# A change to a kernel

A Trainium2 kernel in raw Bass. Each change is traced through the code before it is run; then its result is given, and at the end why.

## The inputs

From the reference program:

~~~python
kernel_name = 'mk_adj_preln_d1_adj_r2_d8f14c'
_drawn_inputs = setup_inputs
def setup_inputs(seed: int=0):
    np.random.seed(seed)
    _w = jnp.asarray
    def _rec_inputs():
        import jax
        import jax.numpy as jnp
        _gk = jax.random.key(seed)
        x = -0.0005207 + 1.001 * jax.random.normal(jax.random.fold_in(_gk, 1), (4096, 128), jnp.float32)
        _a = jax.random.bernoulli(jax.random.fold_in(_gk, 2), 0.000488281, (4096, 4096))
        _a = jnp.logical_or(_a, jnp.swapaxes(_a, -1, -2))
        _a = jnp.logical_or(_a, jnp.eye(4096, dtype=bool))
        adj = _a.astype(jnp.int32)
        return (x, adj)
    x, adj = _rec_inputs()
    def _L0_gnn_setup():
        import jax, jax.numpy as jnp
        import numpy as np
        N = 4096
        D_IN = 128
        D_OUT = 128
        NEG_INF = -9000000000000000.0
        key = jax.random.key(seed)
        k1, k2, k3, k4 = jax.random.split(key, 4)
        node_features = jax.random.normal(k1, (N, D_IN), dtype=jnp.float32)
        adjacency_matrix = jax.random.randint(k2, (N, N), 0, 2, dtype=jnp.int32)
        W = jax.random.normal(k3, (D_OUT, D_IN), dtype=jnp.float32) / np.sqrt(D_IN)
        b_W = jnp.zeros((D_OUT,), dtype=jnp.float32)
        a_vec = jax.random.normal(k4, (2 * D_OUT,), dtype=jnp.float32) / np.sqrt(2 * D_OUT)
        b_a = jnp.zeros((1,), dtype=jnp.float32)
        return {'node_features': node_features, 'adjacency_matrix': adjacency_matrix, 'W': W, 'b_W': b_W, 'a_vec': a_vec, 'b_a': b_a}
    _L0_gnn_all = _L0_gnn_setup()
    _L0_gnn_in = {k: v for k, v in _L0_gnn_all.items() if k in ('W', 'b_W', 'a_vec', 'b_a')}
    del _L0_gnn_all
    return {'x': x, 'adj': adj, 'L0_gnn_W': _L0_gnn_in['W'], 'L0_gnn_b_W': _L0_gnn_in['b_W'], 'L0_gnn_a_vec': _L0_gnn_in['a_vec'], 'L0_gnn_b_a': _L0_gnn_in['b_a']}
def setup_inputs(seed=0):
    import zlib
    import numpy as np
    out = dict(_drawn_inputs(seed))
    spreads = {'L0_gnn_b_W': (0.0, 0.1)}
    factors = {}
    for name, (base, spread) in spreads.items():
        noise = np.random.default_rng([zlib.crc32(name.encode()), seed]).standard_normal(out[name].shape)
        drawn = base * np.exp(spread * noise) if base else spread * noise
        out[name] = jnp.asarray(drawn.astype(out[name].dtype))
    for name, factor in factors.items():
        out[name] = (out[name] * factor).astype(out[name].dtype)
    return out
~~~

## The kernel

This version passes the check below. Parts that the changes do not touch are left out, as marked.

~~~python
import math
from contextlib import ExitStack
import concourse.bass as bass
from concourse import mybir
P = 128
ALU = mybir.AluOpType
ACT = mybir.ActivationFunctionType
F32 = mybir.dt.float32
I32 = mybir.dt.int32
BF16 = mybir.dt.bfloat16
F16 = mybir.dt.float16
AX_X = mybir.AxisListType.X
AX_XY = mybir.AxisListType.XY
RMAX = bass.bass_isa.ReduceOp.max
LN_EPS = 1e-5
SLOPE = 0.2
NEG_INF = -9e15
LOW_SCALE = 2048.0
SHIFT = 11 * math.log(2.0)
SHIFT_MAX = 2.75
SPREAD_MAX = 12.0
def gat_layer_kernel(nc, x, adj, W, b_W, a_vec, b_a, out):
    N, DIN = x.shape
    DOUT = W.shape[0]
    assert DIN == P and DOUT == P and N % P == 0
    NT = N // P
    NF = DOUT + 1
    BT = 8
    BC = BT * P
    NB = N // BC
    QC = N // 2
    PER = 2
    NIT = NT // PER
    LEAD = 2
    AHEAD = 3
    CT = 4
    NCH = NT // CT
    STEPS = 8
    with ExitStack() as ctx:
        def sb(name, shape, dt):
            return ctx.enter_context(nc.sbuf_tensor(name, shape, dt))
        def sem(name):
            return ctx.enter_context(nc.semaphore(name))
        adj_sb = sb("adj_sb", [P, 2 * PER, QC], I32)
        sgn = sb("sgn", [P, PER, N], BF16)
        code = sb("code", [P, PER, N], BF16)
        t_row = sb("t_row", [P, N], F32)
        ct = sb("ct", [P, 4, BC], F16)
        dt_ = sb("dt_", [P, 4, BC], F16)
        U = sb("U", [P, NT, 2 * NF], F16)
        V = sb("V", [P, NT, 2 * NF], F16)
        H = sb("H", [P, NT, NF], F32)
        x_sb = sb("x_sb", [P, NT, DIN], F32)
        Z = sb("Z", [P, NT, NF], F32)
# ... lines 55 to 58 left out
        WT = sb("WT", [P, DOUT + 2], F32)
# ... lines 60 to 64 left out
        identb = sb("identb", [P, P], BF16)
# ... lines 66 to 73 left out
        negs = sb("negs", [P, NT], F32)
# ... lines 75 to 96 left out
        ps_t = ctx.enter_context(nc.psum_tensor("ps_t", [P, 4, 512], F32))
        ps_a = ctx.enter_context(nc.psum_tensor("ps_a", [P, 4, 512], F32))
        def tbank(i):
            return ps_t[:, i, :].bitcast(BF16)
        s_adj = [sem(f"s_adj{i}") for i in range(2 * PER)]
# ... lines 102 to 121 left out
        s_tr = sem("s_tr")
        s_z = sem("s_z")
        s_ew = sem("s_ew")
        u_low = sem("u_low")
# ... lines 126 to 128 left out
        v_low = sem("v_low")
# ... lines 130 to 140 left out
        sgn_ready = sem("sgn_ready")
        code_ready = sem("code_ready")
        tp_ready = sem("tp_ready")
        d_ready = sem("d_ready")
        c_ready = sem("c_ready")
        mm_done = sem("mm_done")
# ... lines 147 to 166 left out
        g_out = sem("g_out")
        adj_t = adj.rearrange("(g p) n -> p g n", p=P)
        x_t = x.rearrange("(g p) d -> p g d", p=P)
        out_t = out.rearrange("(g p) d -> p g d", p=P)
        def chained(eng, s):
            count = [0]
            def step(ins):
                count[0] += 1
                ins.then_inc(s, 1)
                eng.wait_ge(s, count[0])
            return step
        with nc.Block() as block:
            def rounds(eng, body, first=1):
                for it in range(first):
                    body(it)
                with eng.Fori(first, NIT - 1) as it:
                    body(it)
                body(NIT - 1)
            def past(eng, s, it, per, value):
                if isinstance(it, int):
                    if per * it + value > 0:
                        eng.wait_ge(s, per * it + value)
                else:
                    eng.wait_ge(s, it * per + value)
            def last_round(it):
                return isinstance(it, int) and it == NIT - 1
            def hooked(step, before):
                def body(it):
                    for n in range(PER * NB):
                        if isinstance(it, int) and it == 0 and n in before:
                            before[n]()
                        step(it, n)
                return body
            def finish_step(k, stage):
                return NB * (k + 1) + LEAD + stage
            def finishes(it, n, stages, finish):
                for k in range(PER):
                    for stage in stages:
                        back, at = divmod(finish_step(k, stage), PER * NB)
                        if at == n and not (isinstance(it, int) and it < back):
                            finish(it - back, k, stage)
            def finishes_after(stages, finish):
                for k in range(PER):
                    for stage in stages:
                        if finish_step(k, stage) >= PER * NB:
                            finish(NIT - 1, k, stage)
            @block.sync
            def _(sp):
                def load_x(c):
                    r = slice(2 * c * CT, 2 * (c + 1) * CT)
                    sp.dma_start(x_sb[:, r, :], x_t[:, r, :]).then_inc(s_x[c], 16)
                load_x(0)
                sp.dma_start(Wn[:], W).then_inc(s_w, 16)
                for k in range(2):
                    sp.dma_start(a_sb[:, k:k + 1], a_vec[k * P:(k + 1) * P].rearrange("(p a) -> p a", a=1)
                                 ).then_inc(s_w, 16)
                sp.dma_start(b_col[:], b_W.rearrange("(p a) -> p a", a=1)).then_inc(s_w, 16)
                for c in range(1, NCH // 2):
                    load_x(c)
                sp.dma_start(ba_row[:], b_a.rearrange("(a n) -> a n", a=1).to_broadcast([P, 1])).then_inc(s_b, 16)
                sp.dma_start(b_row[:], b_W.rearrange("(a n) -> a n", a=1).to_broadcast([P, DOUT])).then_inc(s_b, 16)
                for h in range(2 * PER):
                    sp.dma_start(adj_sb[:, h, :],
                                 adj_t[:, h // 2, (h % 2) * QC:(h % 2 + 1) * QC]).then_inc(s_adj[h], 16)
                def load(it):
                    tile = [sp.snap(it * PER + k) if not isinstance(it, int) else it * PER + k for k in range(PER)]
                    for h in range(2 * PER):
                        past(sp, sgn_ready, it, 2 * PER, h + 1 - 2 * PER)
                        sp.dma_start(adj_sb[:, h:h + 1, :],
                                     adj_t[:, bass.ds(tile[h // 2], 1), (h % 2) * QC:(h % 2 + 1) * QC]
                                     ).then_inc(s_adj[h], 16)
                def store(it):
                    first = it * PER if isinstance(it, int) else sp.snap(it * PER)
                    past(sp, res_ready, it, PER, PER)
                    sp.dma_start(out_t[:, bass.ds(first, PER), :],
                                 Z[:, bass.ds(first, PER), 0:DOUT]).then_inc(s_out, 16)
                load(1)
                with sp.Fori(2, NIT) as it:
                    load(it)
                    store(it - 2)
                store(NIT - 2)
                store(NIT - 1)
                sp.wait_ge(s_out, 16 * NIT)
            @block.scalar
            def _(act):
                def signs(it, h):
                    past(act, s_adj[h], it, 16, 16)
                    past(act, code_ready, it, PER * NB, 2 * h + 2 - PER * NB)
                    nc.scalar.activation(sgn[:, h // 2, (h % 2) * QC:(h % 2 + 1) * QC], adj_sb[:, h, :], ACT.Sign,
                                         bias=c_half[:, 0:1]).then_inc(sgn_ready, 1)
                def c_part(it, n):
                    past(act, d_ready, it, PER * NB, n + 1)
                    past(act, mm_done, it, PER * NB, n + 1 - 4)
                    nc.scalar.activation(ct[:, n % 4, :], tbank(n % 4), ACT.Relu,
                                         bias=c_one[:, 0:1]).then_inc(c_ready, 1)
                def finish(it, k, stage):
                    past(act, mm_done, it, PER * NB, NB * (k + 1))
                    past(act, res_ready, it, PER, k + 1 - PER)
                    nc.scalar.activation(fin[:, k, 0, :], ps_a[:, 2 * k, 0:2 * NF], ACT.Copy,
                                         scale=ab[:, 0, bass.ds(it * PER + k, 1)]).then_inc(fin_a, 1)
                def relu_chunk(c):
                    act.wait_ge(s_xT, c + 1)
                    if c >= 2:
                        act.wait_ge(s_h, c - 1)
                    nc.scalar.activation(hT[:, (c % 2) * 512:(c % 2) * 512 + 512], ps_t[:, c % 2, :],
                                         ACT.Relu).then_inc(s_hT, 1)
                def take_chunk(c):
                    act.wait_ge(s_h, c + 1)
                    nc.scalar.activation(t_row[:, c * 512:(c + 1) * 512], ps_t[:, 2 + c % 2, :],
                                         ACT.Identity, bias=cc[:, 1:2]).then_inc(s_tr, 1)
                    act.wait_ge(s_st, c + 1)
                    k = 2 * (c % 2)
                    nc.scalar.activation(
                        H[:, c * CT:(c + 1) * CT, 0:DOUT].rearrange("p (k a) n -> p k a n", k=2),
                        ps_a[:, k:k + 2, 0:2 * (DOUT + 2)].rearrange("p k (a n) -> p k a n", a=2)[:, :, :, 0:DOUT],
                        ACT.Copy).then_inc(s_hs, 1)
                def high(c):
                    act.wait_ge(v_scaled, c + 1)
                    nc.scalar.activation(V[:, c * CT:(c + 1) * CT, 0:NF], vf[:, c % 2], ACT.Copy).then_inc(v_high, 1)
                def low(c):
                    act.wait_ge(v_left, c + 1)
                    nc.scalar.activation(V[:, c * CT:(c + 1) * CT, NF:2 * NF], vd[:, c % 2], ACT.Copy,
                                         scale=LOW_SCALE).then_inc(v_low, 1)
                def std(q):
                    r = slice(2 * CT * q, 2 * CT * (q + 1))
                    act.wait_ge(s_var, q + 1)
                    nc.scalar.activation(rstd[:, 0, r], mv[:, r, 1], ACT.Sqrt, bias=c_eps[:, 0:1]).then_inc(s_std, 1)
                def weights(q):
                    r = slice(2 * CT * q, 2 * CT * (q + 1))
                    if q == 0:
                        act.wait_ge(s_R, 1)
                    act.wait_ge(s_st, 2 * q + 2)
                    nc.scalar.activation(ew[:, 0, r], tcol[:, r], ACT.Exp, bias=tt[:, 2:3]).then_inc(s_ew, 1)
                    nc.scalar.activation(ew[:, 1, r], tcol[:, r], ACT.Exp, bias=tt[:, 3:4],
                                         scale=SLOPE).then_inc(s_ew, 1)
                def row_factors():
                    act.wait_ge(s_z, 2)
                    nc.scalar.activation(ab[:, 0, :], zz[:, 1, :], ACT.Exp)
                    nc.scalar.activation(ab[:, 1, :], zz[:, 3, :], ACT.Exp).then_inc(s_ab, 1)
                act.wait_ge(s_cst, 1)
                std(0)
                act.wait_ge(s_wsq, 1)
                nc.scalar.activation(gg[:, 1:2], gg[:, 0:1], ACT.Sqrt).then_inc(s_wsq, 1)
                relu_chunk(0)
                act.wait_ge(s_was, 3)
                after = {
                    2: [(high, 0)],
                    3: [(weights, 1), (high, 1), (low, 0)],
                    4: [(lambda h: signs(0, h), 0), (high, 2), (low, 1)],
                    5: [(weights, 2), (high, 3), (low, 2)],
                    6: [(lambda h: signs(0, h), 1), (high, 4), (low, 3)],
                    7: [(weights, 3), (lambda h: signs(0, h), 2)],
                }
                for c in range(NCH):
                    if c == 0:
                        std(1)
                    if c + 1 < NCH:
                        relu_chunk(c + 1)
                    take_chunk(c)
                    if c < 2:
                        std(c + 2)
                    if c == 1:
                        weights(0)
                    for piece, at in after.get(c, []):
                        piece(at)
                def split_v(*pieces):
                    for kind, c in pieces:
                        kind(c)
                before = {
                    0: lambda: split_v((high, 5), (low, 4)),
                    1: lambda: split_v((high, 6), (low, 5)),
                    2: lambda: split_v((high, 7), (low, 6), (low, 7)),
                    3: row_factors,
                }
                def step(it, n):
                    if n % 2 == 0:
                        h = n // 2 + AHEAD
                        if h < 2 * PER:
                            signs(it, h)
                        elif not last_round(it):
                            signs(it + 1, h - 2 * PER)
                    c_part(it, n)
                    finishes(it, n, [0], finish)
                rounds(act, hooked(step, before), first=2)
                finishes_after([0], finish)
            @block.vector
            def _(dve):
                step_ = chained(dve, s_dve)
                def codes(it, n):
                    past(dve, sgn_ready, it, 2 * PER, n // 2 + 1)
                    past(dve, tp_ready, it, PER * NB, n + 1 - PER * NB)
                    r = slice((n % NB) * BC, (n % NB + 1) * BC)
                    nc.vector.scalar_tensor_tensor(code[:, n // NB, r], t_row[:, r],
                                                   negs[:, bass.ds(it * PER + n // NB, 1)],
                                                   sgn[:, n // NB, r], ALU.is_gt, ALU.add).then_inc(code_ready, 1)
                def d_part(it, n):
                    past(dve, tp_ready, it, PER * NB, n + 1)
                    past(dve, mm_done, it, PER * NB, n + 1 - 4)
                    nc.vector.tensor_scalar(dt_[:, n % 4, :], tbank(n % 4), 1.0, None,
                                            ALU.is_equal).then_inc(d_ready, 1)
                def finish(it, k, stage):
                    g = bass.ds(it * PER + k, 1)
                    if stage == 1:
                        past(dve, fin_a, it, PER, k + 1)
                        nc.vector.scalar_tensor_tensor(fin[:, k, 1, :], ps_a[:, 2 * k + 1, 0:2 * NF],
                                                       ab[:, 1, g], fin[:, k, 0, :],
                                                       ALU.mult, ALU.add).then_inc(fin_b, 1)
                    elif stage == 2:
                        past(dve, fin_b, it, PER, k + 1)
                        nc.vector.scalar_tensor_tensor(den[:, g], fin[:, k, 1, 2 * NF - 1:2 * NF], 1.0 / LOW_SCALE,
                                                       fin[:, k, 1, DOUT:NF], ALU.mult, ALU.add).then_inc(s_den, 1)
                    elif stage == 3:
                        past(dve, s_den, it, PER, k + 1)
                        nc.vector.reciprocal(rden[:, g], den[:, g]).then_inc(s_rden, 1)
                    else:
                        past(dve, s_rden, it, PER, k + 1)
                        nc.vector.tensor_scalar(rg[:, g], rden[:, g], gg[:, 3:4], None,
                                                ALU.mult).then_inc(s_rg, 1)
                def statistics(q):
                    dve.wait_ge(s_x[q], 16)
                    for g in range(2 * CT * q, 2 * CT * (q + 1)):
                        last = nc.vector.bn_stats(stats[:, g, :], x_sb[:, g, :])
                    step_(last)
                    for g in range(2 * CT * q, 2 * CT * (q + 1)):
                        last = nc.vector.bn_aggr(mv[:, g, :], stats[:, g, :])
                    last.then_inc(s_var, 1)
                def inverse(q):
                    r = slice(2 * CT * q, 2 * CT * (q + 1))
                    dve.wait_ge(s_std, q + 1)
                    step_(nc.vector.reciprocal(rstd[:, 1, r], rstd[:, 0, r]))
                def normalise(c):
                    for g in range(c * CT, (c + 1) * CT):
                        last = nc.vector.tensor_scalar(Z[:, g, 0:DIN], x_sb[:, g, :], mv[:, g, 0:1],
                                                       rstd[:, 1, g:g + 1], ALU.subtract, ALU.mult)
                    last.then_inc(s_xn, 1)
                def s_and_t(c):
                    k = 2 * (c % 2)
                    r = slice(c * CT, (c + 1) * CT)
                    v = ps_a[:, k:k + 2, 0:2 * (DOUT + 2)].rearrange("p k (a n) -> p k a n", a=2)
                    dve.wait_ge(s_h, c + 1)
                    nc.vector.tensor_scalar(scol[:, r].rearrange("p (k a) -> p k a", k=2), v[:, :, :, DOUT],
                                            cc[:, 0:1], None, ALU.add).then_inc(s_s, 1)
                    nc.vector.tensor_scalar(tcol[:, r].rearrange("p (k a) -> p k a", k=2), v[:, :, :, DOUT + 1],
                                            cc[:, 1:2], None, ALU.add).then_inc(s_st, 1)
                    dve.wait_ge(s_s, c + 1)
                    nc.vector.tensor_scalar(negs[:, r], scol[:, r], -1.0, None, ALU.mult).then_inc(s_neg, 1)
                def split_u(c):
                    r = slice(c * CT, (c + 1) * CT)
                    dve.wait_ge(s_ew, 2 * (c // 2) + 2)
                    dve.wait_ge(s_hs, c + 1)
                    step_(nc.vector.tensor_tensor(uf[:, 0], H[:, r, :],
                                                  ew[:, 0, r].to_broadcast([P, CT, NF]), ALU.mult))
                    step_(nc.vector.tensor_copy(U[:, r, 0:NF], uf[:, 0]))
                    if c >= 1:
                        dve.wait_ge(u_low, c)
                    step_(nc.vector.tensor_tensor(uf[:, 1], uf[:, 0], U[:, r, 0:NF], ALU.subtract))
                    nc.vector.tensor_scalar(U[:, r, NF:2 * NF], uf[:, 1], LOW_SCALE, None, ALU.mult).then_inc(u_low, 1)
                statistics(0)
                dve.wait_ge(s_w, 64)
                step_(nc.vector.tensor_tensor(wsq, Wn[:], Wn[:], ALU.mult))
                nc.vector.tensor_reduce(gg[:, 0:1], wsq, AX_X, ALU.add).then_inc(s_wsq, 1)
                dve.wait_ge(s_cst, 1)
                nc.vector.tensor_scalar(bbc[:], ones[:], b_col[:, 0:1], None, ALU.mult).then_inc(s_bbc, 1)
# ... lines 430 to 444 left out
                dve.wait_ge(s_b, 32)
                nc.vector.tensor_tensor(cc[:, 0:1], cc[:, 0:1], ba_row[:], ALU.add).then_inc(s_was, 1)
                dve.wait_ge(s_was, 3)
                def scale_point():
                    dve.wait_ge(s_tp, 2)
                    nc.vector.tensor_scalar(tt[:, 2:3], tx[:, 0:1], -1.0, SHIFT, ALU.mult, ALU.add)
                    nc.vector.tensor_scalar(tt[:, 3:4], tx[:, 0:1], -SLOPE, SHIFT, ALU.mult, ALU.add).then_inc(s_R, 1)
                def batch_codes(n):
                    dve.wait_ge(s_neg, 1)
                    dve.wait_ge(s_tr, 2 * n + 2)
                    codes(0, n)
                def first_maximum():
                    dve.wait_ge(s_st, 1)
                    nc.vector.tensor_reduce(tt[:, 0:1], tcol[:, 0:CT], AX_X, ALU.max).then_inc(s_tp, 1)
                def rest(q):
                    statistics(q)
                    inverse(q)
                def both(c):
                    normalise(c)
                    normalise(c + 1)
                rest(1)
                both(2)
                s_and_t(0)
                first_maximum()
                statistics(2)
                s_and_t(1)
                scale_point()
                inverse(2)
                both(4)
                statistics(3)
                s_and_t(2)
                inverse(3)
                both(6)
                split_u(0)
                s_and_t(3)
                split_u(1)
                s_and_t(4)
                split_u(2)
                s_and_t(5)
                split_u(3)
                batch_codes(0)
                s_and_t(6)
                split_u(4)
                batch_codes(1)
                s_and_t(7)
                split_u(5)
                dve.wait_ge(s_st, NCH)
                nc.vector.tensor_reduce(tt[:, 4:5], tcol[:], AX_X, ALU.max)
                nc.vector.tensor_reduce(tt[:, 5:6], tcol[:], AX_X, ALU.min, negate=True).then_inc(s_tp, 1)
                dve.wait_ge(s_neg, NCH)
                dve.wait_ge(s_tr, NCH)
                def row_exponents():
                    dve.wait_ge(s_tp, 4)
                    step_(nc.vector.tensor_tensor(tt[:, 6:7], tx[:, 1:2], tx[:, 0:1], ALU.subtract))
                    nc.vector.tensor_scalar(tt[:, 7:8], tt[:, 6:7], SLOPE, None, ALU.mult)
                    nc.vector.tensor_tensor(tt[:, 8:9], tx[:, 1:2], tx[:, 2:3], ALU.add)
                    nc.vector.tensor_scalar(zz[:, 0, :], scol[:], tx[:, 1:2], 1.0 - SLOPE, ALU.add, ALU.mult)
                    step_(nc.vector.tensor_scalar(zz[:, 2, :], scol[:], tx[:, 1:2], SLOPE - 1.0, ALU.add, ALU.mult))
                    nc.vector.tensor_scalar(zz[:, 1, :], zz[:, 0, :], 0.0, tt[:, 6:7], ALU.min,
                                            ALU.subtract).then_inc(s_z, 1)
                    nc.vector.tensor_scalar(zz[:, 3, :], zz[:, 2, :], 0.0, tt[:, 7:8], ALU.min,
                                            ALU.subtract).then_inc(s_z, 1)
                    nc.vector.tensor_scalar(bad[:, NT:NT + 1], tt[:, 8:9], SPREAD_MAX, -1.0, ALU.is_le, ALU.mult)
                    nc.vector.tensor_scalar(bad[:, NT + 1:NT + 2], tt[:, 6:7], SHIFT_MAX, -1.0, ALU.is_le,
                                            ALU.mult).then_inc(s_gate, 1)
                def step(it, n):
                    if n + LEAD < PER * NB:
                        codes(it, n + LEAD)
                    elif not last_round(it):
                        codes(it + 1, n + LEAD - PER * NB)
                    d_part(it, n)
                    finishes(it, n, [1, 2, 3, 4], finish)
                before = {1: lambda: split_u(6), 2: lambda: (split_u(7), row_exponents())}
                rounds(dve, hooked(step, before))
                finishes_after([1, 2, 3, 4], finish)
                dve.wait_ge(s_den, NT)
                dve.wait_ge(s_gate, 1)
                nc.vector.tensor_scalar(bad[:, 0:NT], den[:], 0.0, -1.0, ALU.is_gt, ALU.mult).then_inc(s_bad, 1)
                dve.wait_ge(s_bad, 1)
                nc.vector.tensor_reduce(bad[:, NT + 2:NT + 3], bad[:, 0:NT + 2], AX_X, ALU.max).then_inc(s_bad, 1)
                dve.wait_ge(s_bad, 3)
                nc.vector.tensor_scalar(flag[:], bad[:, NT + 3:NT + 4], 1.0, None, ALU.add).then_inc(s_flag, 1)
            @block.gpsimd
            def _(pool):
                step = chained(pool, s_pl)
                nc.gpsimd.memset(ones[:], 1.0)
                nc.gpsimd.memset(c_half[:], -0.5)
                nc.gpsimd.memset(c_one[:], -1.0)
                nc.gpsimd.memset(c_eps[:], LN_EPS)
                step(nc.gpsimd.memset(ident[:], 0.0))
                nc.gpsimd.affine_select(out=ident[:], in_=ident[:], compare_op=ALU.not_equal, fill=1.0,
                                        base=0, pattern=[[-1, P]], channel_multiplier=1).then_inc(s_cst, 1)
                pool.wait_ge(s_cst, 1)
                nc.gpsimd.tensor_copy(identb[:], ident[:]).then_inc(s_idb, 1)
                nc.gpsimd.memset(low_unit[:], 1.0 / LOW_SCALE).then_inc(s_idb, 1)
                pool.wait_ge(s_g, 1)
# ... lines 541 to 543 left out
                def scale_v(c):
                    r = slice(c * CT, (c + 1) * CT)
                    pool.wait_ge(s_ew, 2 * (c // 2) + 2)
                    pool.wait_ge(s_hs, c + 1)
                    if c >= 2:
                        pool.wait_ge(v_left, c - 1)
                    nc.gpsimd.tensor_tensor(vf[:, c % 2], H[:, r, :],
                                            ew[:, 1, r].to_broadcast([P, CT, NF]), ALU.mult).then_inc(v_scaled, 1)
                def left_v(c):
                    pool.wait_ge(v_high, c + 1)
                    if c >= 2:
                        pool.wait_ge(v_low, c - 1)
                    nc.gpsimd.tensor_tensor(vd[:, c % 2], vf[:, c % 2], V[:, c * CT:(c + 1) * CT, 0:NF],
                                            ALU.subtract).then_inc(v_left, 1)
# ... lines 558 to 567 left out
                for q in range(NCH // 2):
                    r = slice(2 * CT * q, 2 * CT * (q + 1))
                    nc.gpsimd.tensor_tensor(x_sb[:, r, :], x_sb[:, r, :],
                                            b_row[:].rearrange("p (a n) -> p a n", a=1).to_broadcast([P, 2 * CT, DIN]),
                                            ALU.add).then_inc(s_xb, 1)
                pool.wait_ge(s_idb, 2)
                pool.wait_ge(s_xb, NCH // 2)
                with pool.Fori(0, NIT) as it:
                    for k in range(PER):
                        g = bass.ds(it * PER + k, 1)
                        pool.wait_ge(fin_b, it * PER + k + 1)
                        nc.gpsimd.tensor_tensor(mix[:, k, 0, :], fin[:, k, 1, NF:2 * NF - 1], low_unit[:],
                                                ALU.mult).then_inc(p_low, 1)
                        pool.wait_ge(p_low, it * PER + k + 1)
                        nc.gpsimd.tensor_tensor(mix[:, k, 1, :], mix[:, k, 0, :],
                                                fin[:, k, 1, 0:DOUT], ALU.add).then_inc(p_sum, 1)
                        pool.wait_ge(p_sum, it * PER + k + 1)
                        pool.wait_ge(s_rg, it * PER + k + 1)
# ... lines 586 to 588 left out
                        nc.gpsimd.tensor_tensor(Z[:, g, 0:DOUT], mix[:, k, 2:3, :], x_sb[:, g, :],
                                                ALU.add).then_inc(res_ready, 1)
                pool.wait_ge(s_bad, 2)
                nc.gpsimd.partition_all_reduce(bad[:, NT + 3:NT + 4], bad[:, NT + 2:NT + 3], P,
                                               RMAX).then_inc(s_bad, 1)
            @block.tensor
            def _(pe):
                def transposes(it, n):
                    past(pe, code_ready, it, PER * NB, n + 1)
                    past(pe, c_ready, it, PER * NB, n + 1 - 4)
                    for j in range(BT):
                        col = (n % NB) * BC + j * P
                        ins = nc.tensor.transpose(tbank(n % 4)[:, j * P:(j + 1) * P],
                                                  code[:, n // NB, col:col + P], identb[:])
                    ins.then_inc(tp_ready, 1)
                def products(it, n):
                    k = n // NB
                    past(pe, c_ready, it, PER * NB, n + 1)
                    if isinstance(it, int) and it == 0 and n < NB:
                        pe.wait_ge(u_low, 2 * n + 2)
                        pe.wait_ge(v_low, 2 * n + 2)
                    if n % NB == 0:
                        past(pe, fin_b, it, PER, k + 1 - PER)
                    for j in range(BT):
                        jt = (n % NB) * BT + j
                        for m, (part, data) in enumerate(((ct, U), (dt_, V))):
                            ins = nc.tensor.matmul(ps_a[:, 2 * k + m, 0:2 * NF], part[:, n % 4, j * P:(j + 1) * P],
                                                   data[:, jt, :], start=(jt == 0), stop=(jt == NT - 1))
                    ins.then_inc(mm_done, 1)
                pe.wait_ge(s_cst, 1)
                pe.wait_ge(s_w, 64)
                nc.tensor.transpose(ps_a[:, 0, 0:P], Wn[:], ident[:]).then_inc(s_wT, 1)
                pe.wait_ge(s_bbc, 1)
                nc.tensor.matmul(ps_a[:, 1, 0:2], Wn[:], a_sb[:], start=True, stop=True)
                nc.tensor.matmul(ps_a[:, 2, 0:2], bbc[:], a_sb[:], start=True, stop=True).then_inc(s_wa, 1)
                def turn_chunk(c):
                    pe.wait_ge(s_xn, c + 1)
                    if c >= 2:
                        pe.wait_ge(s_hT, c - 1)
                    for j in range(CT):
                        last = nc.tensor.transpose(ps_t[:, c % 2, j * P:(j + 1) * P],
                                                   Z[:, c * CT + j, 0:DIN], ident[:])
                    last.then_inc(s_xT, 1)
                turn_chunk(0)
                pe.wait_ge(s_was, 3)
                pe.wait_ge(s_wTs, 1)
                for c in range(NCH):
                    if c + 1 < NCH:
                        turn_chunk(c + 1)
                    pe.wait_ge(s_hT, c + 1)
                    if c >= 2:
                        pe.wait_ge(s_hs, c - 1)
                        pe.wait_ge(s_tr, c - 1)
                    h = hT[:, (c % 2) * 512:(c % 2) * 512 + 512]
                    for j in range(CT):
                        at = (j % 2) * (DOUT + 2)
                        nc.tensor.matmul(ps_a[:, 2 * (c % 2) + j // 2, at:at + DOUT + 2],
                                         h[:, j * P:(j + 1) * P], WT[:], start=(j % 2 == 0), stop=(j % 2 == 1),
                                         skip_group_check=True)
                    nc.tensor.matmul(ps_t[:, 2 + c % 2, :], wa2[:], h, start=True, stop=True).then_inc(s_h, 1)
                pe.wait_ge(s_idb, 2)
                pe.wait_ge(s_tr, NCH)
                pe.wait_ge(s_hs, NCH)
                def step(it, n):
                    if n + LEAD < PER * NB:
                        transposes(it, n + LEAD)
                    elif not last_round(it):
                        transposes(it + 1, n + LEAD - PER * NB)
                    products(it, n)
# ... lines 658 to 660 left out
        with nc.Block() as block:
# ... lines 662 to 667 left out
            def needed(eng):
                return eng.value_load(flag[0:1, 0:1], min_val=0, max_val=1)
            @block.gpsimd
            def _(pool):
                with pool.If(needed(pool) > 0):
                    with pool.Fori(0, NT) as g:
                        pool.dma_start(conn, adj_t[:, bass.ds(g, 1), :]).then_inc(g_adj, 16)
                        pool.wait_ge(g_res, g + 1)
                        pool.dma_start(out_t[:, bass.ds(g, 1), :], Z[:, bass.ds(g, 1), 0:DOUT]).then_inc(g_out, 16)
                        pool.wait_ge(g_out, g * 16 + 16)
            @block.vector
            def _(dve):
                with dve.If(needed(dve) > 0):
                    with dve.Fori(0, NT) as g:
                        g1 = bass.ds(g, 1)
                        done = [0]
                        def step(ins):
                            done[0] += 1
                            ins.then_inc(g_dve, 1)
                            dve.wait_ge(g_dve, g * STEPS + done[0])
                        dve.wait_ge(g_adj, g * 16 + 16)
                        step(nc.vector.tensor_scalar(score, t_row[:], scol[:, g1], None, ALU.add))
                        step(nc.vector.scalar_tensor_tensor(score, score, SLOPE, score, ALU.mult, ALU.max))
                        step(nc.vector.tensor_scalar(keep, conn, 0.0, None, ALU.is_gt))
                        step(nc.vector.tensor_tensor(score, score, keep, ALU.mult))
                        step(nc.vector.tensor_scalar(keep, keep, -1.0, -NEG_INF, ALU.add, ALU.mult))
                        step(nc.vector.tensor_tensor(score, score, keep, ALU.add))
                        nc.vector.tensor_reduce(tt[:, 9:10], score, AX_X, ALU.max, negate=True).then_inc(g_sc, 1)
                        dve.wait_ge(g_mm, g * (NT // 4) + NT // 4)
                        step(nc.vector.reciprocal(rden[:, g1], den[:, g1]))
                        step(nc.vector.tensor_scalar(rg[:, g1], rden[:, g1], gg[:, 3:4], None, ALU.mult))
                        nc.vector.scalar_tensor_tensor(Z[:, g1, 0:DOUT], ps_a[:, 0:1, 0:DOUT], rg[:, g1],
                                                       x_sb[:, g1, :], ALU.mult, ALU.add).then_inc(g_res, 1)
                        assert done[0] == STEPS
            @block.scalar
            def _(act):
                with act.If(needed(act) > 0):
                    with act.Fori(0, NT) as g:
                        act.wait_ge(g_sc, g + 1)
                        nc.scalar.activation(keep, score, ACT.Exp, bias=tt[:, 9:10],
                                             accum_out=den[:, bass.ds(g, 1)]).then_inc(g_exp, 1)
                        for q in range(NT // 4):
                            act.wait_ge(g_tp, g * (NT // 4) + q + 1)
                            nc.scalar.activation(pT[:, 0:512], ps_t[:, 0, :], ACT.Copy).then_inc(g_ev, 1)
                            act.wait_ge(g_mm, g * (NT // 4) + q + 1)
            @block.tensor
            def _(pe):
                with pe.If(needed(pe) > 0):
                    with pe.Fori(0, NT) as g:
                        pe.wait_ge(g_exp, g + 1)
                        for q in range(NT // 4):
                            for j in range(4):
                                ins = nc.tensor.transpose(ps_t[:, 0, j * P:(j + 1) * P],
                                                          keep[:, (4 * q + j) * P:(4 * q + j + 1) * P], ident[:])
                            ins.then_inc(g_tp, 1)
                            pe.wait_ge(g_ev, g * (NT // 4) + q + 1)
                            for j in range(4):
                                jt = 4 * q + j
                                ins = nc.tensor.matmul(acc[:, 0:DOUT], pT[:, j * P:(j + 1) * P], H[:, jt, 0:DOUT],
                                                       start=(jt == 0), stop=(jt == NT - 1))
                            ins.then_inc(g_mm, 1)
                        pe.wait_ge(g_res, g + 1)
_INS = ["x", "adj", "L0_gnn_W", "L0_gnn_b_W", "L0_gnn_a_vec", "L0_gnn_b_a"]
def kernel(**inputs):
# ... lines 732 to 736 left out
    for name in _INS:
        a = np.ascontiguousarray(inputs[name])
        arrays[f"in_{name}"] = a
        args.append(nc.dram_tensor(f"in_{name}", a.shape, mybir.dt.from_np(a.dtype), kind="ExternalInput").ap())
    out = nc.dram_tensor("out", arrays["in_x"].shape, mybir.dt.float32, kind="ExternalOutput").ap()
# ... lines 742 to 745 left out
~~~

## The check

Each version is built for the chip and then run in the instruction-level simulator with its race detector on. The run must end, and the outputs must be finite and agree with the reference within bounds. A version can fail by a data race, a semaphore race, a deadlock, NaN or inf, wrong values, a read of memory that it has not written, or a refusal by the build. The simulator fills memory that was never written with NaN and refuses most reads of bytes that still belong to an earlier tile.

## Change 1, to the kernel above

~~~diff
--- before.py
+++ after.py
@@ -188,6 +188,14 @@
                         eng.wait_ge(s, per * it + value)
                 else:
                     eng.wait_ge(s, it * per + value)
+            def place(it, n):
+                return (n % PER, n // PER) if isinstance(it, int) and it == 0 else divmod(n, NB)
+            def step_of(it, k, b):
+                return PER * b + k if isinstance(it, int) and it == 0 else NB * k + b
+            def half_place(it, o):
+                return (o % PER, o // PER) if isinstance(it, int) and it == 0 else divmod(o, 2)
+            def half_order(it, k, half):
+                return PER * half + k if isinstance(it, int) and it == 0 else 2 * k + half
             def last_round(it):
                 return isinstance(it, int) and it == NIT - 1
             def hooked(step, before):
@@ -197,18 +205,20 @@
                             before[n]()
                         step(it, n)
                 return body
-            def finish_step(k, stage):
-                return NB * (k + 1) + LEAD + stage
+            def finish_step(it, k, stage):
+                return step_of(it, k, NB - 1) + 1 + LEAD + stage
             def finishes(it, n, stages, finish):
-                for k in range(PER):
-                    for stage in stages:
-                        back, at = divmod(finish_step(k, stage), PER * NB)
-                        if at == n and not (isinstance(it, int) and it < back):
-                            finish(it - back, k, stage)
+                for back in (1, 0):
+                    if isinstance(it, int) and it < back:
+                        continue
+                    for k in range(PER):
+                        for stage in stages:
+                            if finish_step(it - back, k, stage) == back * PER * NB + n:
+                                finish(it - back, k, stage)
             def finishes_after(stages, finish):
                 for k in range(PER):
                     for stage in stages:
-                        if finish_step(k, stage) >= PER * NB:
+                        if finish_step(NIT - 1, k, stage) >= PER * NB:
                             finish(NIT - 1, k, stage)
             @block.sync
             def _(sp):
@@ -225,13 +235,14 @@
                     load_x(c)
                 sp.dma_start(ba_row[:], b_a.rearrange("(a n) -> a n", a=1).to_broadcast([P, 1])).then_inc(s_b, 16)
                 sp.dma_start(b_row[:], b_W.rearrange("(a n) -> a n", a=1).to_broadcast([P, DOUT])).then_inc(s_b, 16)
-                for h in range(2 * PER):
-                    sp.dma_start(adj_sb[:, h, :],
-                                 adj_t[:, h // 2, (h % 2) * QC:(h % 2 + 1) * QC]).then_inc(s_adj[h], 16)
+                for o in range(2 * PER):
+                    k, half = half_place(0, o)
+                    sp.dma_start(adj_sb[:, 2 * k + half, :],
+                                 adj_t[:, k, half * QC:(half + 1) * QC]).then_inc(s_adj[2 * k + half], 16)
                 def load(it):
                     tile = [sp.snap(it * PER + k) if not isinstance(it, int) else it * PER + k for k in range(PER)]
                     for h in range(2 * PER):
-                        past(sp, sgn_ready, it, 2 * PER, h + 1 - 2 * PER)
+                        past(sp, sgn_ready, it, 2 * PER, half_order(it - 1, h // 2, h % 2) + 1 - 2 * PER)
                         sp.dma_start(adj_sb[:, h:h + 1, :],
                                      adj_t[:, bass.ds(tile[h // 2], 1), (h % 2) * QC:(h % 2 + 1) * QC]
                                      ).then_inc(s_adj[h], 16)
@@ -249,10 +260,12 @@
                 sp.wait_ge(s_out, 16 * NIT)
             @block.scalar
             def _(act):
-                def signs(it, h):
-                    past(act, s_adj[h], it, 16, 16)
-                    past(act, code_ready, it, PER * NB, 2 * h + 2 - PER * NB)
-                    nc.scalar.activation(sgn[:, h // 2, (h % 2) * QC:(h % 2 + 1) * QC], adj_sb[:, h, :], ACT.Sign,
+                def signs(it, o):
+                    k, half = half_place(it, o)
+                    past(act, s_adj[2 * k + half], it, 16, 16)
+                    if not (isinstance(it, int) and it == 0):
+                        past(act, code_ready, it, PER * NB, step_of(it - 1, k, 2 * half + 1) + 1 - PER * NB)
+                    nc.scalar.activation(sgn[:, k, half * QC:(half + 1) * QC], adj_sb[:, 2 * k + half, :], ACT.Sign,
                                          bias=c_half[:, 0:1]).then_inc(sgn_ready, 1)
                 def c_part(it, n):
                     past(act, d_ready, it, PER * NB, n + 1)
@@ -260,7 +273,7 @@
                     nc.scalar.activation(ct[:, n % 4, :], tbank(n % 4), ACT.Relu,
                                          bias=c_one[:, 0:1]).then_inc(c_ready, 1)
                 def finish(it, k, stage):
-                    past(act, mm_done, it, PER * NB, NB * (k + 1))
+                    past(act, mm_done, it, PER * NB, step_of(it, k, NB - 1) + 1)
                     past(act, res_ready, it, PER, k + 1 - PER)
                     nc.scalar.activation(fin[:, k, 0, :], ps_a[:, 2 * k, 0:2 * NF], ACT.Copy,
                                          scale=ab[:, 0, bass.ds(it * PER + k, 1)]).then_inc(fin_a, 1)
@@ -310,12 +323,13 @@
                 relu_chunk(0)
                 act.wait_ge(s_was, 3)
                 after = {
+                    0: [(lambda o: signs(0, o), 0)],
                     2: [(high, 0)],
-                    3: [(weights, 1), (high, 1), (low, 0)],
-                    4: [(lambda h: signs(0, h), 0), (high, 2), (low, 1)],
-                    5: [(weights, 2), (high, 3), (low, 2)],
-                    6: [(lambda h: signs(0, h), 1), (high, 4), (low, 3)],
-                    7: [(weights, 3), (lambda h: signs(0, h), 2)],
+                    3: [(weights, 1), (low, 0), (high, 1)],
+                    4: [(low, 1)],
+                    5: [(weights, 2), (high, 2)],
+                    6: [(low, 2), (high, 3)],
+                    7: [(weights, 3), (lambda o: signs(0, o), 1), (low, 3)],
                 }
                 for c in range(NCH):
                     if c == 0:
@@ -333,10 +347,12 @@
                     for kind, c in pieces:
                         kind(c)
                 before = {
-                    0: lambda: split_v((high, 5), (low, 4)),
-                    1: lambda: split_v((high, 6), (low, 5)),
-                    2: lambda: split_v((high, 7), (low, 6), (low, 7)),
-                    3: row_factors,
+                    0: lambda: signs(0, 2),
+                    1: lambda: split_v((high, 4), (low, 4)),
+                    2: lambda: split_v((high, 5), (low, 5)),
+                    3: lambda: split_v((high, 6), (low, 6)),
+                    4: lambda: split_v((high, 7), (low, 7)),
+                    5: row_factors,
                 }
                 def step(it, n):
                     if n % 2 == 0:
@@ -353,12 +369,14 @@
             def _(dve):
                 step_ = chained(dve, s_dve)
                 def codes(it, n):
-                    past(dve, sgn_ready, it, 2 * PER, n // 2 + 1)
-                    past(dve, tp_ready, it, PER * NB, n + 1 - PER * NB)
-                    r = slice((n % NB) * BC, (n % NB + 1) * BC)
-                    nc.vector.scalar_tensor_tensor(code[:, n // NB, r], t_row[:, r],
-                                                   negs[:, bass.ds(it * PER + n // NB, 1)],
-                                                   sgn[:, n // NB, r], ALU.is_gt, ALU.add).then_inc(code_ready, 1)
+                    k, b = place(it, n)
+                    past(dve, sgn_ready, it, 2 * PER, half_order(it, k, b // 2) + 1)
+                    if not (isinstance(it, int) and it == 0):
+                        past(dve, tp_ready, it, PER * NB, step_of(it - 1, k, b) + 1 - PER * NB)
+                    r = slice(b * BC, (b + 1) * BC)
+                    nc.vector.scalar_tensor_tensor(code[:, k, r], t_row[:, r],
+                                                   negs[:, bass.ds(it * PER + k, 1)],
+                                                   sgn[:, k, r], ALU.is_gt, ALU.add).then_inc(code_ready, 1)
                 def d_part(it, n):
                     past(dve, tp_ready, it, PER * NB, n + 1)
                     past(dve, mm_done, it, PER * NB, n + 1 - 4)
@@ -451,7 +469,7 @@
                     nc.vector.tensor_scalar(tt[:, 3:4], tx[:, 0:1], -SLOPE, SHIFT, ALU.mult, ALU.add).then_inc(s_R, 1)
                 def batch_codes(n):
                     dve.wait_ge(s_neg, 1)
-                    dve.wait_ge(s_tr, 2 * n + 2)
+                    dve.wait_ge(s_tr, 2 * place(0, n)[1] + 2)
                     codes(0, n)
                 def first_maximum():
                     dve.wait_ge(s_st, 1)
@@ -475,19 +493,15 @@
                 s_and_t(2)
                 inverse(3)
                 both(6)
+                s_and_t(3)
                 split_u(0)
-                s_and_t(3)
+                s_and_t(4)
                 split_u(1)
-                s_and_t(4)
-                split_u(2)
                 s_and_t(5)
-                split_u(3)
                 batch_codes(0)
                 s_and_t(6)
-                split_u(4)
                 batch_codes(1)
                 s_and_t(7)
-                split_u(5)
                 dve.wait_ge(s_st, NCH)
                 nc.vector.tensor_reduce(tt[:, 4:5], tcol[:], AX_X, ALU.max)
                 nc.vector.tensor_reduce(tt[:, 5:6], tcol[:], AX_X, ALU.min, negate=True).then_inc(s_tp, 1)
@@ -514,8 +528,10 @@
                         codes(it + 1, n + LEAD - PER * NB)
                     d_part(it, n)
                     finishes(it, n, [1, 2, 3, 4], finish)
-                before = {1: lambda: split_u(6), 2: lambda: (split_u(7), row_exponents())}
-                rounds(dve, hooked(step, before))
+                before = {1: lambda: split_u(2), 2: lambda: split_u(3), 3: lambda: split_u(4),
+                          4: lambda: split_u(5), 5: lambda: split_u(6), 6: lambda: split_u(7),
+                          7: row_exponents}
+                rounds(dve, hooked(step, before), first=2)
                 finishes_after([1, 2, 3, 4], finish)
                 dve.wait_ge(s_den, NT)
                 dve.wait_ge(s_gate, 1)
@@ -596,21 +612,22 @@
                 def transposes(it, n):
                     past(pe, code_ready, it, PER * NB, n + 1)
                     past(pe, c_ready, it, PER * NB, n + 1 - 4)
+                    k, b = place(it, n)
                     for j in range(BT):
-                        col = (n % NB) * BC + j * P
+                        col = b * BC + j * P
                         ins = nc.tensor.transpose(tbank(n % 4)[:, j * P:(j + 1) * P],
-                                                  code[:, n // NB, col:col + P], identb[:])
+                                                  code[:, k, col:col + P], identb[:])
                     ins.then_inc(tp_ready, 1)
                 def products(it, n):
-                    k = n // NB
+                    k, b = place(it, n)
                     past(pe, c_ready, it, PER * NB, n + 1)
-                    if isinstance(it, int) and it == 0 and n < NB:
-                        pe.wait_ge(u_low, 2 * n + 2)
-                        pe.wait_ge(v_low, 2 * n + 2)
-                    if n % NB == 0:
+                    if isinstance(it, int) and it == 0:
+                        pe.wait_ge(u_low, 2 * b + 2)
+                        pe.wait_ge(v_low, 2 * b + 2)
+                    if b == 0:
                         past(pe, fin_b, it, PER, k + 1 - PER)
                     for j in range(BT):
-                        jt = (n % NB) * BT + j
+                        jt = b * BT + j
                         for m, (part, data) in enumerate(((ct, U), (dt_, V))):
                             ins = nc.tensor.matmul(ps_a[:, 2 * k + m, 0:2 * NF], part[:, n % 4, j * P:(j + 1) * P],
                                                    data[:, jt, :], start=(jt == 0), stop=(jt == NT - 1))
~~~

### Trace

1. Hunks in order.
   - Helpers `place`, `step_of`, `half_place` and `half_order` are added. For round 0 they interleave the two tiles; for later rounds they keep the old order.
   - `finish_step` takes `it`; `finishes` and `finishes_after` are rewritten around it.
   - Sync: the first four `adj_sb` loads go out in the new half order. `load` waits `sgn_ready` through `half_order(it - 1, ...)`.
   - Scalar: `signs(it, o)` addresses `sgn[:, k, half]` and `adj_sb[:, 2k+half]`, and its `code_ready` wait goes through `step_of`. `finish` waits `mm_done` through `step_of`. The `after` and `before` tables are rescheduled.
   - Vector: `codes` uses `place` and `half_order`. `batch_codes` changes its `s_tr` count. The `split_u` calls move, `before` is new, and `first=2`.
   - Tensor: `transposes` and `products` use `place`; the `u_low`/`v_low` waits cover all of round 0.

2. Constants: N=4096, NT=32, NB=4, PER=2, PER*NB=8, NIT=16, NCH=8, LEAD=2. In round 0, steps n=0..7 give (k,b) = (0,0),(1,0),(0,1),(1,1),(0,2),(1,2),(0,3),(1,3). `step_of(0,k,b)` = 2b+k inverts it. Halves o=0..3 give (k,half) = (0,0),(1,0),(0,1),(1,1), and `half_order` inverts that. The maps agree with each other.

3. Sync. For `load(1)`, h=0..3 map to orders 0,2,1,3, so the waits are `sgn_ready` ≥ 1,3,2,4. Does each slot get overwritten only after its sign? Slot h=1 is (0, half 1), read by `signs(0, 2)`, the third increment, and the wait is 3. Slot h=2 is read by `signs(0, 1)`, and the wait is 2. For a symbolic `it` ≥ 2 the order is h, so the wait is 4*it+h-3, as before. The slots are safe.

4. Scalar `signs` in round 1. The `code_ready` wait is 8 + step_of(0,k,2*half+1) + 1 - 8, giving 3, 7, 4, 8 for (0,0),(0,1),(1,0),(1,1). The last reader of `sgn[:, 0, first half]` is step 2 (b=1), the third increment; for (0,1) it is step 6, the seventh. Each wait covers its last reader.

5. Finishes. For round 0, `finish_step` is 9+stage for k=0 and 10+stage for k=1, so nothing finishes inside round 0. In round 1 the Scalar part (stage 0) falls at n=1 and n=2, and DVE stages 1..4 at n=2..5 and 3..6. Round 1's own k=0 finish comes at n=6, after both. The order stays k=0 then k=1, so the `fin_a`, `fin_b`, `s_den` and `s_rg` counts match. `products(1, 0)` waits `fin_b` ≥ 1, which comes from DVE step (1,2). That step's `d_part` needs `tp_ready` ≥ 11, supplied by `transposes(1, 2)`, issued before `products(1, 0)`. The Scalar finish needs `mm_done` ≥ 7, met by `products(0, 6)`. No cycle arises there. With `first=2` on the Vector queue, round 1 is an int, so its look-back to round 0 is built with the interleaved numbers; from round 2 the default order holds.

6. PSUM in round 0: `products` alternates between banks 0,1 (k=0) and 2,3 (k=1) of `ps_a`. Does opening two groups at once lose sums? The Trainium skill's PSUM page says `first_mm` clears bits only in the bank holding the output. The four groups sit in four banks, so they do not disturb one another.

7. Moved splits. `products(0, n)` needs `u_low` ≥ 2b+2. DVE has `split_u` 0 and 1 in the preamble and 2..7 at steps 1..6. `d_part(0, 5)` needs `transposes(0, 5)`, which follows `products(0, 2)` (u_low 4, done at DVE step 2). `d_part(0, 7)` follows `products(0, 4)` (u_low 6, done at step 4). `d_part(1, 1)` follows `products(0, 6)` (u_low 8, done at step 6). The U side closes.

8. V side: Scalar now issues `low(0)` before `high(1)`. `low(0)` needs `v_left` ≥ 1, and `left_v(0)` needs `v_high` ≥ 1, from `high(0)` at c=2. The Pool calls that order `scale_v` and `left_v` are in the left-out lines 558 to 567, so their interleaving is not judged here.

9. Now the Vector preamble against the Scalar preamble. The new DVE order is `s_and_t(5)`, `batch_codes(0)`, `s_and_t(6)`, `batch_codes(1)`, `s_and_t(7)`. `batch_codes(0)` calls `codes(0, 0)`: place (0,0), wait `sgn_ready` ≥ half_order(0,0,0)+1 = 1. Scalar meets it by `signs(0, 0)` in `after[0]`, and `s_tr` ≥ 2 comes from `take_chunk(1)`. That one is met.

10. `batch_codes(1)` calls `codes(0, 1)`: place(0,1) = (1,0), so b//2 = 0. The wait is `past(dve, sgn_ready, it, 2 * PER, half_order(it, k, b // 2) + 1)`, with half_order(0,1,0) = 2*0+1 = 1, so `sgn_ready` ≥ 2. In the old code step 1 was the second quarter of tile 0 and needed n // 2 + 1 = 1, which `signs` 0 in `after[4]` gave.

11. Where does the second `sgn_ready` increment come from? `signs` is the only printed place that increments it. The first three calls in Scalar program order are `signs(0, 0)` in `after[0]`, then `signs(0, 1)` in `after[7]`, then `signs(0, 2)` in `before[0]`. So the second increment belongs to `after[7]`.

12. What must Scalar pass before `after[7]`? The loop `for c in range(NCH)` runs `take_chunk(7)` first, which holds `act.wait_ge(s_st, c + 1)`, that is `s_st` ≥ 8. Inside `after[7]` the entry before `signs` is `(weights, 3)`, with `act.wait_ge(s_st, 2 * q + 2)`, again 8. So Scalar stands at `s_st` ≥ 8 before it can issue `signs(0, 1)`.

13. Who raises `s_st` to 8? `s_and_t(c)` adds one per call: `.then_inc(s_st, 1)` on the `tcol` instruction. The calls for c=0..6 precede `batch_codes(1)`, so `s_st` = 7 there. The eighth is `s_and_t(7)`, which stands after `batch_codes(1)` on the same queue. `dve.wait_ge` blocks that queue, and the Trainium skill gives each engine its own instruction stream and describes VectorE's queue as strict FIFO, so `s_and_t(7)` cannot overtake.

14. The cycle is closed: DVE waits for `sgn_ready` ≥ 2 with `s_st` at 7, and Scalar waits for `s_st` ≥ 8 with `sgn_ready` at 1. Could a partial path escape? PE can still produce `s_h` = 8: its last chunk needs `s_hs` ≥ 6 and `s_tr` ≥ 6, both reached. That lets Scalar do the `t_row` part of chunk 7 and then stop at `s_st`. Sync at `load(1)` passes h=0 at `sgn_ready` 1 and then stops at 3. Neither raises either of the two counts.

15. Remaining places. The later waits (`signs(1, 1)` at `code_ready` 7, `row_exponents` at step 7) are never reached. The left-out lines 430 to 444 are DVE setup before the preamble; an extra `s_st` increment there would falsify the per-chunk counts that `s_and_t` and `take_chunk` share.

16. Weighing: steps 3 to 7 found consistent numbering, with no race or bank conflict. Steps 9 to 14 show a cycle between the Vector and Scalar queues that depends on no timing and stands in the preamble, before any output is written. The forecast is a hang: DVE in `codes(0, 1)` on `sgn_ready` ≥ 2, Scalar in `take_chunk(7)` on `s_st` ≥ 8.

Verdict before the run: it deadlocks (chance of passing: 2 in 100).

### Result

The version deadlocked.

~~~text
DeadlockException: Deadlock detected!
simulate(): machine quiescent with 23 timeline(s) still parked — deadlock:
  core 0 I-1182: parked on SemWait { wait: SyncWait { sync_type: semaphore, id: 132, ant_name: Some("v_high"), wait_mode: sem_ge_imm, wait_value: Some(5), wait_reg: None }, receive_overhead_ns: 8 }
  core 0 I-1395: parked on SemWait { wait: SyncWait { sync_type: semaphore, id: 126, ant_name: Some("s_hs"), wait_mode: sem_ge_imm, wait_value: Some(8), wait_reg: None }, receive_overhead_ns: 12 }
  core 0 I-233: parked on SemWait { wait: SyncWait { sync_type: semaphore, id: 139, ant_name: Some("s_st"), wait_mode: sem_ge_imm, wait_value: Some(8), wait_reg: None }, receive_overhead_ns: 8 }
[cut]
~~~

## Trying a fix

Step 14 found this cycle. The message's `s_st` wait for 8 on I-1395's successor line, I-233, matches `take_chunk(7)`. The `v_high` wait for 5 fits `left_v(4)`, since `high(4)` follows in `before`. The cut message prints no `sgn_ready` wait. `s_and_t(7)` must precede `batch_codes(1)`.

~~~diff
--- before.py
+++ after.py
@@ -501,6 +501,6 @@
                 batch_codes(0)
                 s_and_t(6)
+                s_and_t(7)
                 batch_codes(1)
-                s_and_t(7)
                 dve.wait_ge(s_st, NCH)
                 nc.vector.tensor_reduce(tt[:, 4:5], tcol[:], AX_X, ALU.max)
~~~

`s_and_t(7)` needs only `s_h` at 8, which PE reaches, so `s_st` reaches 8, Scalar issues `signs(0, 1)` and `codes(0, 1)` passes. The next risk is `row_factors` at Scalar step 5 waiting for `row_exponents` at DVE step 7: `d_part(0, 6)` needs `transposes(0, 6)` and `mm_done` 3, both reachable with `c_ready` at 4. The left-out Pool order and the `s_tp` 4 it likely supplies remain the main doubt. Chance of passing: 88 in 100.

The patched version passed the check.

The run confirms that the reordered queue ends without a race; the patched version was not run on a chip. The patch cures the cycle and gives up only issuing `codes(0, 1)` ahead of `s_and_t(7)`. "must precede" is too strong: `signs(0, 1)` in `after[6]` would, by the printed waits, also break the cycle. "needs only `s_h` at 8" omits `dve.wait_ge(s_s, c + 1)`, met by its own first instruction. Pool's order and the source of `s_tp` 4 stand in left-out lines, so the try could not check them; that they do not block rests on the passing run alone.

## Why change 1 failed

The rule comes from the code: a blocking wait may not stand, on its own queue, ahead of work that the other queue needs before it can give the awaited increment. Before the change, step 1 needed only `sgn_ready` 1, given by `signs` 0 in `after[4]`, behind `s_st` 5. A chip would hang too, since engines synchronise only through semaphores by the Trainium skill's architecture page; not run.

The trace in hindsight. The forecast was right. Steps 10 to 13 decided it and hold. Step 8 left Pool's order open; the printed `v_high` wait at 5 shows Pool stopped likely at `left_v(4)`, which fits `high(0)` to `high(3)` issued. Step 15's doubt about left-out `s_st` increments is settled: the wait at 8 was still parked. The patched version keeps the renumbering of steps 2 to 7, and it runs clean in the simulator.

To carry over. When a change reorders which piece a step consumes, recount the semaphore value that each early wait now needs, find the statement giving that increment, and check that no wait ahead of it on its queue needs work standing behind the first wait.
